# A change to a kernel

A Trainium2 kernel in Tile for eight cores. Each change is traced through the code before it is run; then its result is given, and at the end why.

## The inputs

From the reference program:

~~~python
kernel_name = 'mk_seq_postln_d1_jaxref_r8_5bcde5'
_drawn_inputs = setup_float32
def setup_float32(seed: int=0):
    np.random.seed(seed)
    _w = jnp.asarray
    def _L0_attn_setup():
        import jax, jax.numpy as jnp
        import numpy as np
        HEADS = 64
        DIM_HEAD = 64
        SCALE = DIM_HEAD ** (-0.5)
        EPS = 1e-06
        key = jax.random.key(0)
        ks = jax.random.split(key, 6)
        b, s, dim = (2, 512, 128)
        inner = HEADS * DIM_HEAD
        std = 0.02
        return {'x': jax.random.normal(ks[0], (b, s, dim), dtype=jnp.float32), 'Wq': jax.random.normal(ks[1], (dim, inner), dtype=jnp.float32) * std, 'Wk': jax.random.normal(ks[2], (dim, inner), dtype=jnp.float32) * std, 'Wv': jax.random.normal(ks[3], (dim, inner), dtype=jnp.float32) * std, 'Wo': jax.random.normal(ks[4], (inner, dim), dtype=jnp.float32) * std, 'bo': jnp.zeros((dim,), dtype=jnp.float32)}
    _L0_attn_in = _L0_attn_setup()
    def _L0_ffn_setup():
        import jax, jax.numpy as jnp
        import numpy as np
        BLOCK = 16
        _GRID = jnp.array([0.0, 0.5, 1.0, 1.5, 2.0, 3.0, 4.0, 6.0], dtype=jnp.float32)
        _MID = jnp.array([0.25, 0.75, 1.25, 1.75, 2.5, 3.5, 5.0], dtype=jnp.float32)
        def fp4_quant_dequant(x):
            shape = x.shape
            xb = x.reshape(shape[:-1] + (shape[-1] // BLOCK, BLOCK))
            scale = jnp.max(jnp.abs(xb), axis=-1, keepdims=True) / 6.0
            scale = jnp.maximum(scale, jnp.float32(1e-12))
            xn = xb / scale
            idx = jnp.searchsorted(_MID, jnp.abs(xn))
            q = _GRID[idx] * jnp.sign(xn) * scale
            return q.reshape(shape)
        def fp4_linear(x, w):
            xq = fp4_quant_dequant(x)
            wq = fp4_quant_dequant(w)
            return jnp.einsum('bsk,nk->bsn', xq, wq)
        key = jax.random.key(0)
        k1, k2, k3, k4 = jax.random.split(key, 4)
        H, I = (128, 352)
        x = jax.random.normal(k1, (4, 512, H), dtype=jnp.float32)
        w_gate = jax.random.normal(k2, (I, H), dtype=jnp.float32) * 0.02
        w_up = jax.random.normal(k3, (I, H), dtype=jnp.float32) * 0.02
        w_down = jax.random.normal(k4, (H, I), dtype=jnp.float32) * 0.02
        return {'x': x, 'w_gate': w_gate, 'w_up': w_up, 'w_down': w_down}
    _L0_ffn_in = _L0_ffn_setup()
    _d = {'L0_attn_x': _L0_attn_in['x'], 'L0_attn_Wq': _L0_attn_in['Wq'], 'L0_attn_Wk': _L0_attn_in['Wk'], 'L0_attn_Wv': _L0_attn_in['Wv'], 'L0_attn_Wo': _L0_attn_in['Wo'], 'L0_attn_bo': _L0_attn_in['bo'], 'L0_ffn_w_gate': _L0_ffn_in['w_gate'], 'L0_ffn_w_up': _L0_ffn_in['w_up'], 'L0_ffn_w_down': _L0_ffn_in['w_down']}
    _x0 = _d['L0_attn_x']
    _d['L0_attn_x'] = jax.random.normal(jax.random.fold_in(jax.random.key(0), 1), (32, 256, 128), dtype=_x0.dtype)
    del _x0
    return _d
def setup_float32(seed=0):
    import zlib
    import numpy as np
    out = dict(_drawn_inputs(seed))
    spreads = {'L0_attn_bo': (0.0, 0.1)}
    factors = {'L0_attn_Wk': 5.071, 'L0_ffn_w_gate': 5.777, 'L0_ffn_w_up': 5.683, 'L0_ffn_w_down': 5.703}
    for name, (base, spread) in spreads.items():
        noise = np.random.default_rng([zlib.crc32(name.encode()), seed]).standard_normal(out[name].shape)
        drawn = base * np.exp(spread * noise) if base else spread * noise
        out[name] = jnp.asarray(drawn.astype(out[name].dtype))
    for name, factor in factors.items():
        out[name] = (out[name] * factor).astype(out[name].dtype)
    return out
def setup_inputs():
    return {k: jnp.asarray(v).astype(jnp.bfloat16) for k, v in setup_float32(0).items()}
~~~

## The kernel

This version passes the check below.

~~~python
from contextlib import ExitStack
import concourse.bass as bass
from concourse import masks, mybir
dt = mybir.dt
ACT = mybir.ActivationFunctionType
ALU = mybir.AluOpType
AX = mybir.AxisListType
F32, BF, FH, I32 = dt.float32, dt.bfloat16, dt.float16, dt.int32
NCH = 4
H = 64
GROUPS = [7, 7, 7, 7, 6, 6, 6, 6, 6, 6]
KLAT = 0.21
KSLOT = 10
QB = 1
HB = 1
ACTG = (2, 7)
UNIT = 0.265
PERIOD = 29.0
BIAS = {'K': [-0.74, -0.64, 0.79, 1.66], 'V': [-0.37, 0.43, 0.01, 0.01], 'Q': [3.75, 0.57, 4.9, 3.91], 'M': [1.06, 2.23, 4.03, 2.06], 'F': [0.49, -0.55, 6.48, -0.14], 'N': [0.0, 0.0, 0.0, 0.0]}
QPOOL = ('h0', 'h1', 'w', 'x0', 'x1')
PRW = 0.023
STARVE = 0.005
LA = 0.003
TICK = 3.4133
SWP = 0.276
BON = {'K': -0.3, 'KS': 0.2, 'V': 0.03, 'Q': 0.14, 'A': 0.67, 'W': 0.14, 'F': 0.57, 'WQ': 0.28}
BASE = {'K': -1.41, 'KS': -0.18, 'V': 0.12, 'Q': 0.19, 'A': 1.5, 'W': 2.37, 'F': 3.4, 'WQ': 0.81}
SPAN = {'K': 1.11, 'KS': 0.31, 'V': 0.76, 'Q': 1.03, 'A': 0.85, 'W': 0.29, 'F': 1.31, 'WQ': 0.76}
OFF = {'K': [0, 0, 0, 0], 'KS': [0, 0, 0, 0], 'V': [0, 0, 0, 0], 'Q': [0, 0, 0, 0], 'A': [0, 0, 0, 0], 'W': [0, 0, 0, 0], 'F': [0, 0, -4, 0], 'WQ': [0, 0, 0, 0]}
def T(kind, c, f):
    return (c + BASE[kind] + SPAN[kind] * f) * PERIOD + OFF[kind][c]
def DMA_T(nm, g):
    return {"Wk": (11.75, 11.75, 12.1, 12.1, 12.8, 12.8, 12.8, 12.8), "Wv": (16.4,) * 8, "Wq": (20.9,) * 8}[nm][g] if g < 8 else {"Wk": 14.4, "Wv": 19.3, "Wq": 22.5}[nm]
class Op:
    def __init__(self, options, deps, pr, mode, acq, rel, t0):
        self.options, self.deps, self.pr, self.mode, self.acq, self.rel, self.t0 = options, list(deps), pr, mode, list(acq), list(rel), t0
        self.skip_if = self.allow = self.on_commit = self.on_assign = None
        self.done, self.end, self.eng = False, 0.0, None
class Lazy:
    def __init__(self, f):
        self.f = f
    def __getitem__(self, i):
        return self.f()[i]
class Graph:
    def __init__(self):
        self.ops = []
        self.klast = [0.0]
    def op(self, options, deps, pr, mode=None, acq=(), rel=(), t0=0.0, cols=0, bon=0.0, cons=None, bias=0.0, ni=12, chain=False):
        o = Op(options, deps, pr, mode, acq, rel, t0)
        o.chain = chain
        o.cols, o.bon, o.cons, o.bias, o.ni = cols, bon, cons, bias, ni
        self.ops.append(o)
        return o
    @staticmethod
    def lat(a, b):
        if a == b:
            return {"PE": 0.0, "ACT": 0.05, "DVE": 0.13, "POOL": 0.1}[a]
        return 0.2 if a == "PE" else 0.07 if b == "PE" else 0.12
    def schedule(self, res):
        free = {"PE": 0.0, "ACT": 0.0, "DVE": 0.0, "POOL": 0.0}
        tok = {k: [0.0] * n for k, n in res.items()}
        mode = None
        state, cnt = {-1: 0}, {}
        icnt, hist, bstart = [70], [], {0: 8.0}
        def fetch(i, now):
            b = i // 256
            if b in bstart:
                return bstart[b]
            reach = 0.0
            for k, t in reversed(hist):
                if k <= 256 * b - 64:
                    reach = t
                    break
            return max(bstart[b - 1] + 3.65, reach)
        users = {}
        for o in self.ops:
            o.nd = sum(1 for d in o.deps)
            for d in o.deps:
                users.setdefault(id(d), []).append(o)
        ready = []
        out = []
        work = {"PE": 0.0, "ACT": 0.0, "DVE": 0.0, "POOL": 0.0}
        def assign(o):
            ready.append(o)
            if o.skip_if and o.skip_if():
                return
            cand = [p for p in o.options if not o.allow or o.allow(p[0])]
            now = max([d.end for d in o.deps], default=0.0)
            o.options = [min(cand, key=lambda p: max(now, free[p[0]]) + work[p[0]] + p[1] + (o.bias if p[0] == "DVE" else 0.0))]
            work[o.options[0][0]] += o.options[0][1]
            if o.on_assign:
                o.on_assign(o.options[0][0])
        def finish(o):
            o.done = True
            for u in users.get(id(o), ()):
                u.nd -= 1
                if u.nd == 0:
                    assign(u)
        for o in self.ops:
            if o.nd == 0:
                assign(o)
        left = len(self.ops)
        while left:
            for o in [o for o in ready if o.skip_if and o.skip_if()]:
                ready.remove(o)
                o.eng, o.end = o.deps[0].eng, o.deps[0].end
                finish(o)
                left -= 1
            best = {}
            for o in ready:
                need = {}
                for r in o.acq:
                    need[r] = need.get(r, 0) + 1
                if any(len(tok[r]) < n for r, n in need.items()):
                    continue
                tr = max([sorted(tok[r])[n - 1] for r, n in need.items()], default=0.0)
                for eng, dur, fn in o.options:
                    est = max([free[eng], o.t0, tr] + [d.end + self.lat(d.eng, eng) for d in o.deps] + ([self.klast[0] + KLAT] if eng == "DVE" and o.chain else []))
                    sw = 0.0
                    if eng == "PE":
                        sw = 0.17 if mode and o.mode != mode else 0.0
                        est = max(est, free[eng] + sw, fetch(icnt[0], est))
                    key = self.key(eng, o, est, sw, free, work)
                    if eng not in best or key < best[eng][0]:
                        best[eng] = (key, est, o, dur, fn)
            eng = min(best, key=lambda e: best[e][1])
            _, est, o, dur, fn = best[eng]
            ready.remove(o)
            for r in o.acq:
                tok[r].remove(min(tok[r]))
            o.eng, o.start, o.end = eng, est, est + dur
            if eng == "DVE" and o.chain:
                self.klast[0] = o.end
            work[eng] -= dur
            if eng == "PE":
                mode = o.mode
                hist.append((icnt[0], est))
                b0, b1 = icnt[0] // 256, (icnt[0] + o.ni - 1) // 256
                ft = fetch(icnt[0] + o.ni - 1, est)
                bstart.setdefault(b0, fetch(icnt[0], est))
                bstart.setdefault(b1, ft)
                icnt[0] += o.ni
                t, left_c = est + 0.03, o.cols
                while left_c > 0:
                    k = int(t / TICK)
                    if k not in state:
                        j = k
                        while j - 1 not in state:
                            j -= 1
                        for i in range(j, k + 1):
                            state[i] = (state[i - 1] + 1) if cnt.get(i - 1, 0.0) >= 3060 else 0
                    ghz = (1.2, 2.4, 1.95)[min(state[k], 2)]
                    d = min(left_c / ghz / 1000.0, (k + 1) * TICK - t + 1e-6)
                    cnt[k] = cnt.get(k, 0.0) + d * ghz * 1000.0
                    left_c -= d * ghz * 1000.0 + 1e-3
                    t += d
                o.end = max(t, ft + 0.05 if b1 != b0 else t)
            free[eng] = o.end
            for r in o.rel:
                tok[r].append(o.end + 0.07)
            if o.on_commit:
                o.on_commit(eng)
            out.append((est, len(out), fn))
            finish(o)
            left -= 1
        self.free = free
        return [fn for _, _, fn in sorted(out, key=lambda e: e[:2])]
    def key(self, eng, o, est, sw, free, work):
        if eng == "PE":
            starve = 0.0
            if o.cons:
                starve = max(0.0, min(1.0, (est + o.cons[1] - free[o.cons[0]] - work[o.cons[0]]) / 0.5)) * STARVE
            return (est + (SWP if sw else 0.0) + PRW * o.pr - o.bon - starve, o.pr)
        return (max(est, free[eng] + 0.1), o.pr)
def input_shard_spec():
    return {"L0_attn_x": (("core_a", "core_b", "hbm"), None, None)}
def kernel(tc, ins, outs):
    nc = tc.nc
    ins = {k: v[tuple([slice(None)] * len(v.shape))] for k, v in ins.items()}
    x = ins["L0_attn_x"].flatten_outer_dims()
    out = outs[0][:, :, :].flatten_outer_dims()
    with ExitStack() as st:
        cst = st.enter_context(tc.tile_pool(name="cst", bufs=1))
        big = st.enter_context(tc.tile_pool(name="big", bufs=2))
        wrk = st.enter_context(tc.tile_pool(name="wrk", bufs=2))
        ps = st.enter_context(tc.tile_pool(name="ps", bufs=1, space=bass.MemoryType.PSUM))
        xn = cst.tile([128, NCH, 2, 128], BF, name="xn")
        xv = x[0:768, :].rearrange("(c p u) d -> p c u d", p=128, u=2)
        wst = big.tile([128, 64, 2, 64], FH, name="O", bufs=2)
        wsf = wst[:].rearrange("p a b c -> p (a b c)")
        wraw, wq8, wd8 = wsf[:, 0:1120].bitcast(BF), wsf[:, 1120:1888], wsf[:, 1888:2240].bitcast(BF)
        xr = wsf[:, 4608:4864].bitcast(BF).rearrange("p (h d) -> p h d", h=2)
        bo_b = wsf[:, 4864:4992].bitcast(BF)
        W = {nm: cst.tile([128, 4096], BF, name=nm) for nm in ("Wk", "Wv", "Wq")}
        wup = wsf[:, 4096:4608].bitcast(BF)
        nc.vector.memset(wup, 0.0)
        nc.sync.dma_start(out=xn[:, 0], in_=xv[:, 0])
        def wload(nm, a, b):
            nc.sync.dma_start(out=W[nm][:, a:b], in_=ins["L0_attn_" + nm][:, a:b])
        for a, b in ((0, 512), (512, 1024), (1024, 2048), (2048, 4096)):
            wload("Wk", a, b)
        nc.sync.dma_start(out=xn[:, 1:3], in_=xv[:, 1:3])
        wload("Wv", 0, 2048)
        for k, nm in enumerate(("L0_ffn_w_gate", "L0_ffn_w_up")):
            v = wraw[:, k * 384:(k + 1) * 384].rearrange("p (t d) -> p t d", d=128)
            nc.sync.dma_start(out=v[:, 0:2], in_=ins[nm][0:256, :].rearrange("(t p) d -> p t d", p=128))
            nc.sync.dma_start(out=v[0:96, 2], in_=ins[nm][256:352, :])
        nc.sync.dma_start(out=wraw[:, 768:1120], in_=ins["L0_ffn_w_down"][:, :])
        wload("Wv", 2048, 4096)
        wload("Wq", 0, 2048)
        wload("Wq", 2048, 4096)
        x3 = x[768:1024, :].rearrange("(u r s h) d -> r h s u d", h=2, u=2, r=2)
        for r in range(2):
            for h in range(2):
                nc.sync.dma_start(out=xn[64 * r + 32 * h:64 * r + 32 * h + 32, 3], in_=x3[r, h])
        nc.sync.dma_start(out=xr, in_=x[768:1024, :].rearrange("(q h) d -> q h d", h=2))
        nc.sync.dma_start(out=bo_b, in_=ins["L0_attn_bo"].unsqueeze(0).to_broadcast([128, 128]))
        Wo2 = cst.tile([128, 64, 128], BF, name="Wo2")
        wo = ins["L0_attn_Wo"].rearrange("(i j) n -> i j n", i=64)
        nc.sync.dma_start(out=Wo2[0:64], in_=wo)
        nc.sync.dma_start(out=Wo2[64:128], in_=wo)
        nc.gpsimd.memset(wraw[96:128, 256:384], 0.0)
        nc.gpsimd.memset(wraw[96:128, 640:768], 0.0)
        ident = cst.tile([128, 128], BF, name="ident")
        masks.make_identity(nc, ident[:])
        identf = cst.tile([128, 128], F32, name="identf")
        identh = cst.tile([128, 128], FH, name="identh")
        nc.vector.tensor_copy(out=identh[:], in_=ident[:])
        ident64 = cst.tile([128, 128], FH, name="ident64")
        nc.vector.tensor_scalar(out=ident64[:], in0=ident[:], scalar1=1.0 / 64, scalar2=None, op0=ALU.mult)
        nc.gpsimd.tensor_copy(out=identf[:], in_=ident[:])
        xb = cst.tile([128, NCH, 2, 128], F32, name="xb")
        bob = bo_b.unsqueeze(1)
        def xb_lo():
            nc.gpsimd.tensor_tensor(out=xb[:, 0:3], in0=xn[:, 0:3], in1=bob.unsqueeze(1).to_broadcast([128, 3, 2, 128]), op=ALU.add)
        def xb_hi():
            nc.gpsimd.tensor_tensor(out=xb[:, 3], in0=xr, in1=bob.to_broadcast([128, 2, 128]), op=ALU.add)
        nc.scalar.activation(out=wup[:, 0:2], in_=wup[:, 0:2], func=ACT.Silu)
        epsb = cst.tile([128, 1], F32, name="epsb")
        nc.gpsimd.memset(epsb[:], 8e-6 / 64)
        nhalf = cst.tile([128, 2], F32, name="nhalf")
        nc.gpsimd.memset(nhalf[:], -0.5)
        xT = cst.tile([128, NCH, 2, 128], BF, name="xT")
        ores = [cst.tile([128, 2 if c < NCH - 1 else 1, 128], BF, name=f"ores{c}") for c in range(NCH + 1)]
        WT = {"g": cst.tile([128, 384], FH, name="WgT"), "u": cst.tile([128, 384], FH, name="WuT"), "d": cst.tile([128, 3, 128], BF, name="WdT")}
        g = Graph()
        PE, AC, DV, PO = "PE", "ACT", "DVE", "POOL"
        EN = {DV: nc.vector, PO: nc.gpsimd}
        ST = {}
        def pj(shape, dtype, name, key):
            ST[key] = ps.tile(shape, dtype, name=name, tag="pj", bufs=4)
            return ST[key]
        def xt_pe(c):
            tp = pj([128, 2, 128], BF, "tp", ("tp", c))
            for u in range(2):
                nc.tensor.transpose(tp[:, u], xn[:, c, u], ident[:])
        def warm():
            p = pj([128, 512], F32, "pw", "pw")
            for k in range(4):
                nc.tensor.matmul(p[:], lhsT=wup[:, 0:128], rhs=wup, start=True, stop=True)
        warm0 = g.op([(PE, 1.7, warm)], [], -1.0, mode="A", cols=2048, t0=9.2)
        def warm2():
            for k in range(3):
                nc.tensor.matmul(ST["pw"][:, 0:256], lhsT=wup[:, 0:128], rhs=wup[:, 0:256], start=True, stop=True)
        XT = []
        for c in range(NCH):
            o = g.op([(PE, 0.22, lambda c=c: xt_pe(c))], [], c * 0.1, mode="A", cols=256, acq=["pj"], t0=(10.93, 14.8, 14.8, 25.0)[c])
            if c == 0:
                g.op([(PE, 0.6, warm2)], [o], c * 0.1, mode="A", cols=640)
            XT.append(g.op([(AC, 0.27, lambda c=c: nc.scalar.copy(out=xT[:, c], in_=ST["tp", c][:]))], [o], c * 0.1, rel=["pj"]))
        def proj(wname, c, h0, key):
            p = pj([128, 4, 128], F32, "pj", key)
            for k in range(4):
                w = W[wname][:, (h0 + k) * 64:(h0 + k + 1) * 64]
                for s in range(2):
                    nc.tensor.matmul(p[64 * s:64 * s + 64, k], lhsT=w, rhs=xT[:, c, :, 64 * s:64 * s + 64], start=True, stop=True)
        def relu_dve(out, in_):
            nc.vector.tensor_scalar(out=out, in0=in_, scalar1=0.0, scalar2=None, op0=ALU.max)
        def k_dve(c, o):
            kd = KD[c]
            i = kd.index(o)
            p, acc = ST["K", c, o.g][:], ST["acc", c]
            dst = ST["accb", c][:, len(KA[c])] if i == len(kd) - 1 else acc[:]
            if i == 0:
                relu_dve(dst, p)
            else:
                nc.vector.scalar_tensor_tensor(out=dst, in0=p, scalar=0.0, in1=acc[:], op0=ALU.max, op1=ALU.add)
        def k_act(c, o):
            nc.scalar.activation(out=ST["accb", c][:, KA[c].index(o)], in_=ST["K", c, o.g][:], func=ACT.Relu)
        def k_pe(c, gi, o):
            if ("accb", c) not in ST:
                ST["acc", c] = wrk.tile([128, 4, 128], F32, name="acc", bufs=1)
                ST["accb", c] = wrk.tile([128, KSLOT, 4, 128], FH, name="accb", bufs=1)
            proj("Wk", c, gi * 4, ("K", c, gi))
        NA = {c: 0 for c in range(NCH)}
        KD = {c: [] for c in range(NCH)}
        KA = {c: [] for c in range(NCH)}
        def ks_pe(c):
            accb = ST["accb", c]
            n = len(KA[c]) + (1 if KD[c] else 0)
            kp = pj([128, 128], F32, "kp", ("kp", c))
            for k in range(n):
                for h in range(4):
                    nc.tensor.matmul(kp[:], lhsT=ident64[:], rhs=accb[:, k, h], start=k + h == 0, stop=k == n - 1 and h == 3)
        def ks_red(c):
            ST["ks", c] = wrk.tile([128, 1, 128], FH, name="ks")
            nc.scalar.copy(out=ST["ks", c][:, 0], in_=ST["kp", c][:])
        KS, VE, QE, ATP, WOL = {}, {}, {}, {}, {}
        def add_k(c):
            ev = []
            last = None
            for gi in range(16):
                pr = T("K", c, gi / 16)
                deps = [XT[c]] + ([KS[c - 1]] if c else [])
                o = g.op([(PE, UNIT, lambda c=c, gi=gi: k_pe(c, gi, None))], deps, pr, mode="B", cols=512, ni=16, acq=["pj"], t0=DMA_T("Wk", gi), bon=BON["K"], cons=("ACT", LA))
                e = g.op([], [o], pr, rel=["pj"], bias=BIAS["K"][c])
                e.g = gi
                e.chain = True
                e.options = [(AC, 0.478, lambda c=c, e=e: k_act(c, e)), (DV, 0.602, lambda c=c, e=e: k_dve(c, e))]
                e.on_commit = lambda eng, c=c, e=e: (KA if eng == AC else KD)[c].append(e)
                e.allow = lambda eng, c=c: eng == DV or NA[c] < KSLOT - 1
                e.on_assign = lambda eng, c=c: NA.__setitem__(c, NA[c] + (eng == AC))
                ev.append(e)
            o = g.op([(PE, 2.6, lambda c=c: ks_pe(c))], ev, T("KS", c, 0), mode="A", cols=5120, ni=80, bon=BON["KS"], acq=["pj"])
            KS[c] = g.op([(AC, 0.21, lambda c=c: ks_red(c))], [o], T("KS", c, 1), rel=["pj"])
        def v_alloc(c):
            if ("V", c) not in ST:
                ST["V", c] = big.tile([128, 65, 128], FH, name="V")
            return ST["V", c]
        def q_alloc(c):
            if ("Q", c) not in ST:
                ST["Q", c] = big.tile([128, 128, 64], FH, name="Q")
            return ST["Q", c]
        def ksb(c):
            return ST["ks", c][:].to_broadcast([128, 4, 128])
        def add_v(c):
            free = ATP.get(c - 2, [])
            VE[c] = [g.op([(AC, 0.2, lambda c=c: nc.scalar.copy(out=v_alloc(c)[:, 64:65], in_=ST["ks", c][:])), (PO, 0.35, lambda c=c: nc.gpsimd.tensor_copy(out=v_alloc(c)[:, 64:65], in_=ST["ks", c][:]))], [KS[c]] + free, T("V", c, 0))]
            for gi in range(16):
                pr = T("V", c, gi / 16)
                o = g.op([(PE, UNIT, lambda c=c, gi=gi: proj("Wv", c, gi * 4, ("V", c, gi)))], [XT[c]] + free, pr, mode="B", cols=512, ni=16, acq=["pj"], t0=DMA_T("Wv", gi), bon=BON["V"], cons=("ACT", LA))
                def v_dve(c=c, gi=gi):
                    nc.vector.tensor_tensor(out=v_alloc(c)[:, gi * 4:gi * 4 + 4], in0=ST["V", c, gi][:], in1=ksb(c), op=ALU.mult)
                def v_act(c=c, gi=gi):
                    nc.scalar.copy(out=v_alloc(c)[:, gi * 4:gi * 4 + 4], in_=ST["V", c, gi][:])
                def v_mul(eng, c=c, gi=gi):
                    vs = v_alloc(c)[:, gi * 4:gi * 4 + 4]
                    EN[eng].tensor_tensor(out=vs, in0=vs, in1=ksb(c), op=ALU.mult)
                e = g.op([(AC, 0.478, v_act), (DV, 0.602, v_dve)], [o], pr, rel=["pj"], bias=BIAS["V"][c])
                e.allow = lambda eng, c=c: eng == AC or KS[c].done
                m = g.op([(PO, 1.107, lambda f=v_mul: f(PO)), (DV, 0.34, lambda f=v_mul: f(DV))], [e, KS[c]], pr, bias=BIAS["M"][c])
                m.skip_if = lambda e=e: e.eng == DV
                VE[c].append(m)
        def add_q(c):
            free = ATP.get(c - 2, [])
            QE[c] = []
            for gi in range(16):
                pr = T("Q", c, gi / 16)
                o = g.op([(PE, UNIT, lambda c=c, gi=gi: proj("Wq", c, gi * 4, ("Q", c, gi)))], [XT[c]] + free, pr, mode="B", cols=512, ni=16, acq=["pj"], t0=DMA_T("Wq", gi), bon=BON["Q"], cons=("ACT", LA))
                def dst(c=c, gi=gi):
                    return q_alloc(c)[:, :, gi * 4:(gi + 1) * 4].rearrange("p t h -> p h t")
                QE[c].append(g.op([(AC, 0.478, lambda d=dst, c=c, gi=gi: nc.scalar.activation(out=d(), in_=ST["Q", c, gi][:], func=ACT.Relu)), (DV, 0.602, lambda d=dst, c=c, gi=gi: relu_dve(d(), ST["Q", c, gi][:]))], [o], pr, rel=["pj"], bias=BIAS["Q"][c]))
        ATT = [[(0, 7), (7, 7), (14, 7), (21, 7), (28, 6), (34, 6), (40, 6), (46, 6), (52, 6), (58, 6)],
               [(0, 7), (7, 7), (14, 6), (20, 6), (26, 6), (32, 7), (39, 7), (46, 6), (52, 6), (58, 6)]]
        def at_pe(c, gi):
            if ("O", c) not in ST:
                ST["O", c] = big.tile([128, 64, 2, 64], FH, name="O", bufs=2)
            Q, V = ST["Q", c], ST["V", c]
            s0, n = ATT[c == NCH - 1][gi]
            at = ps.tile([128, 2, 512], F32, name="at", tag="at", bufs=2)
            a4 = at[:, :, 0:455].rearrange("p r (n j) -> p r n j", j=65)
            ST["at", c, gi] = a4
            for s in range(n):
                for r in range(2):
                    for u in range(2):
                        tk = u * 64 + s0 + s
                        nc.tensor.matmul(a4[64 * u:64 * u + 64, r, s], lhsT=Q[64 * r:64 * r + 64, tk], rhs=V[64 * r:64 * r + 64, :, tk], start=True, stop=True)
        def at_n1(c, gi):
            n = ATT[c == NCH - 1][gi][1]
            ST["rc", c, gi] = wrk.tile([128, 2, 7], F32, name="nrm", bufs=4)[:, :, :n]
            nc.vector.tensor_scalar(out=ST["rc", c, gi], in0=ST["at", c, gi][:, :, :n, 64], scalar1=8e-6 / 64, scalar2=None, op0=ALU.add)
        def at_n1a(c, gi):
            n = ATT[c == NCH - 1][gi][1]
            ST["rc", c, gi] = wrk.tile([128, 2, 7], F32, name="nrm", bufs=4)[:, :, :n]
            nc.scalar.activation(out=ST["rc", c, gi], in_=ST["at", c, gi][:, :, :n, 64], func=ACT.Identity, bias=epsb[:], scale=1.0)
        def at_n2(c, gi):
            nc.vector.reciprocal(out=ST["rc", c, gi], in_=ST["rc", c, gi])
        def at_o(c, gi, eng, src):
            s0, n = ATT[c == NCH - 1][gi]
            EN[eng].tensor_tensor(out=ST["O", c][:].rearrange("p j r s -> p r s j")[:, :, s0:s0 + n, :], in0=src, in1=ST["rc", c, gi].unsqueeze(3).to_broadcast([128, 2, n, 64]), op=ALU.mult)
        def at_act(c, gi):
            s0, n = ATT[c == NCH - 1][gi]
            for k in range(n):
                for r in range(2):
                    nc.scalar.activation(out=ST["O", c][:, :, r, s0 + k], in_=ST["at", c, gi][:, r, k, 0:64], func=ACT.Copy, scale=ST["rc", c, gi][:, r, k:k + 1])
        def add_att(c):
            ATP[c] = []
            oe = []
            ofree = WOL.get(c - 2, []) + (wres + xbo if c == 1 else [])
            for gi in range(10):
                pr = T("A", c, gi / 10)
                n = ATT[c == NCH - 1][gi][1]
                o = g.op([(PE, 0.035 * n + 0.03, lambda c=c, gi=gi: at_pe(c, gi))], VE[c] + QE[c] + ofree, pr, mode="C", cols=65 * n, ni=8 * n, bon=BON["A"], cons=("DVE", LA), acq=["at"])
                ATP[c].append(o)
                a2 = g.op([(AC, 0.19, lambda c=c, gi=gi: at_n1a(c, gi)), (DV, 0.08, lambda c=c, gi=gi: at_n1(c, gi))], [o], pr, bias=BIAS['N'][c])
                a2 = g.op([(DV, 0.15, lambda c=c, gi=gi: at_n2(c, gi))], [a2], pr)
                m = g.op([(DV, 0.145 * n, lambda c=c, gi=gi: at_o(c, gi, DV, ST["at", c, gi][:, :, :ATT[c == NCH - 1][gi][1], 0:64]))], [a2], pr, rel=["at"])
                oe.append(m)
                if c == NCH - 1 and gi in ACTG:
                    m.options = [(AC, 0.2 * 2 * n, lambda c=c, gi=gi: at_act(c, gi))]
            return oe
        def wo_pe(c, b):
            if b == 0:
                if c < 2:
                    y = ps.tile([128, 2, 512], F32, name="y", tag="at", bufs=2)
                    ST["y", c] = [y[:, 0, 0:128], y[:, 1, 0:128]]
                else:
                    ST["y", c] = [pj([128, 128], F32, "yu", ("yu", c, u))[:] for u in range(2)]
            y, O = ST["y", c], ST["O", c]
            for j in range(b * 8, b * 8 + 8):
                for u in range(2):
                    nc.tensor.matmul(y[u], lhsT=O[64 * u:64 * u + 64, j].rearrange("p r s -> p (r s)"), rhs=Wo2[64 * u:64 * u + 64, j], start=j == 0, stop=j == 63)
        def wo_half(h, b):
            c = NCH - 1
            if b == 0:
                ST["y3", h] = [pj([128, 64], F32, "yu", ("yu", c, h, u)) for u in range(2)]
            y, O = ST["y3", h], ST["O", c]
            for j in range(b * 8, b * 8 + 8):
                for u in range(2):
                    nc.tensor.matmul(y[u][:], lhsT=Wo2[64 * u:64 * u + 64, j], rhs=O[64 * u:64 * u + 64, j, :, 32 * h:32 * h + 32], start=j == 0, stop=j == 63)
        def wo_cp(h, u):
            if u == 0:
                ST["yT", h] = wrk.tile([128, 128], F32, name="yT", bufs=1)
            nc.scalar.copy(out=ST["yT", h][:, 64 * u:64 * u + 64], in_=ST["y3", h][u][:])
        def wo_xb(h):
            nc.tensor.matmul(pj([128, 128], F32, "yt", ("yt", h))[:], lhsT=identf[:], rhs=xb[:, NCH - 1, h], start=True, stop=False)
        def wo_tr(h):
            nc.tensor.matmul(ST["yt", h][:], lhsT=ST["yT", h][:], rhs=identf[:], start=False, stop=True)
        def add_wo_half(h, oe):
            prev = None
            for b in range(8):
                prev = g.op([(PE, 0.3, lambda b=b: wo_half(h, b))], (oe[5 * h:5 * h + 5] if b == 0 else [prev]), T("W", NCH - 1, (b - 4 * (1 - h)) / 8), mode="W", acq=["pj", "pj"] if b == 0 else [], t0=27.7, cols=512, ni=32, bon=BON["W"])
            cp = [g.op([(AC, 0.12, lambda u=u: wo_cp(h, u))], [prev], T("W", NCH - 1, 1), rel=["pj"]) for u in range(2)]
            x = g.op([(PE, 0.45, lambda: wo_xb(h))], [prev] + xbo, T("W", NCH - 1, 1), mode="A", cols=512, acq=["pj"], bon=BON["F"])
            return g.op([(PE, 0.45, lambda: wo_tr(h))], cp + [x], T("W", NCH - 1, 1), mode="A", cols=512, bon=BON["F"])
        def add_wo(c, oe):
            prev = None
            for b in range(8):
                prev = g.op([(PE, 0.56, lambda c=c, b=b: wo_pe(c, b))], (oe if b == 0 else [prev]), T("W", c, b / 8), mode="W", ni=32, acq=(["at"] if c < 2 else ["pj", "pj"]) if b == 0 else [], t0=27.7, cols=1024, bon=BON["W"])
            WOL[c] = [prev]
            return prev
        def add_quant(tag, n, src, outt, deps, prs, t0=0.0, bias=0.0, half=None, pool=False):
            nb = n // 16
            c1 = n / 960.0
            X = {}
            def s3():
                return src().rearrange("p (b k) -> p b k", k=16)
            def o1():
                X["am"] = wrk.tile([128, nb], F32, name="am" + tag)
                nc.vector.tensor_reduce(out=X["am"][:], in_=s3(), axis=AX.X, op=ALU.max, apply_absolute_value=True)
            def o2():
                X["sc"] = wrk.tile([128, nb], F32, name="sc" + tag)
                nc.vector.tensor_scalar(out=X["sc"][:], in0=X["am"][:], scalar1=(1.0 + 2.0 ** -22) / 6.0, scalar2=1e-12, op0=ALU.mult, op1=ALU.max)
            def o3():
                X["rc"] = wrk.tile([128, nb], F32, name="rc" + tag)
                nc.vector.reciprocal(out=X["rc"][:], in_=X["sc"][:])
            def o4(eng):
                X["v"] = wrk.tile([128, n], F32, name="v" + tag, tag="qv", bufs=QB) if half is None else scr(half)([128, n], F32)
                EN[eng].tensor_tensor(out=X["v"][:, :].rearrange("p (b k) -> p b k", k=16), in0=s3(), in1=X["rc"][:].unsqueeze(2).to_broadcast([128, nb, 16]), op=ALU.mult)
            def o5():
                X["A"] = wrk.tile([128, n], F32, name="A" + tag, tag="qP", bufs=QB) if half is None else scr(half)([128, n], F32)
                nc.scalar.activation(out=X["A"][:, :], in_=X["v"][:, :], func=ACT.Abs, scale=2.0 ** 22 - 4.0)
            def o6():
                X["t"] = wrk.tile([128, n], F32, name="t" + tag, tag="qt", bufs=QB) if half is None else scr(half)([128, n], F32)
                nc.vector.scalar_tensor_tensor(out=X["t"][:, :], in0=X["A"][:, :], scalar=1.5 * 2.0 ** 22, in1=X["v"][:, :], op0=ALU.max, op1=ALU.subtract)
            def o7():
                nc.vector.scalar_tensor_tensor(out=X["v"][:, :], in0=X["A"][:, :], scalar=1.5 * 2.0 ** 22, in1=X["t"][:, :], op0=ALU.max, op1=ALU.subtract)
            def o5b():
                nc.gpsimd.tensor_scalar(out=X["A"][:, :], in0=X["A"][:, :], scalar1=1.5 * 2.0 ** 22, scalar2=None, op0=ALU.max)
            def o6b():
                X["t"] = wrk.tile([128, n], F32, name="t" + tag, tag="qt", bufs=QB)
                nc.gpsimd.tensor_tensor(out=X["t"][:, :], in0=X["A"][:, :], in1=X["v"][:, :], op=ALU.subtract)
            def o7b():
                nc.gpsimd.tensor_tensor(out=X["v"][:, :], in0=X["A"][:, :], in1=X["t"][:, :], op=ALU.subtract)
            def o8(eng):
                o = outt()
                EN[eng].tensor_tensor(out=o.rearrange("p (b k) -> p b k", k=16), in0=X["v"][:, :].rearrange("p (b k) -> p b k", k=16), in1=X["sc"][:].unsqueeze(2).to_broadcast([128, nb, 16]), op=ALU.mult)
            p1 = g.op([(DV, c1 + 0.06, o1)], deps, prs, t0=t0)
            p2 = g.op([(DV, 0.08, o2)], [p1], prs)
            p3 = g.op([(DV, 0.07 + nb * 0.0063, o3)], [p2], prs)
            p4 = g.op([(PO, 0.1 + n * 0.00173, lambda: o4(PO)), (DV, c1 + 0.06, lambda: o4(DV))], [p3], prs, acq=["q"] if half is None else [], bias=bias)
            p5 = g.op([(AC, n / 1200.0 + 0.1, o5)], [p4], prs)
            if pool:
                p5 = g.op([(PO, 0.19 + n * 0.00247, o5b)], [p5], prs)
                p6 = g.op([(PO, 0.14 + n * 0.0021, o6b)], [p5], prs)
                p7 = g.op([(PO, 0.14 + n * 0.0021, o7b)], [p6], prs)
            else:
                p6 = g.op([(DV, c1 + 0.06, o6)], [p5], prs)
                p7 = g.op([(DV, c1 + 0.06, o7)], [p6], prs)
            p8 = g.op([(PO, 0.1 + n * 0.00173, lambda: o8(PO)), (DV, c1 + 0.06, lambda: o8(DV))], [p7], prs, rel=["q"] if half is None else [], bias=bias)
            p8.v_op = p4
            return p8
        def add_weights():
            qs = []
            for k, (k0, k1, o) in enumerate(((0, 384, wq8[:, 0:384]), (384, 768, wq8[:, 384:768]), (768, 1120, wd8[:]))):
                qs.append(add_quant("w%d" % (k // 2), k1 - k0, lambda k0=k0, k1=k1: wraw[:, k0:k1], lambda o=o: o, [], T("WQ", 0, k / 3), t0=17.4, pool="w" in QPOOL))
            res = []
            def gu_t(k):
                tp = pj([128, 384], FH, "tpw", ("tpw", k))
                for t in range(3):
                    nc.tensor.transpose(tp[:, t * 128:(t + 1) * 128], wq8[:, k * 384 + t * 128:k * 384 + (t + 1) * 128], identh[:])
            def d_t():
                tp = pj([128, 3, 128], BF, "tpw", ("tpw", 2))
                for t in range(3):
                    m = 128 if t < 2 else 96
                    nc.tensor.transpose(tp[:m, t], wd8[:, t * 128:t * 128 + m], ident[:])
            def d_c():
                nc.scalar.copy(out=WT["d"][:, 0:2], in_=ST["tpw", 2][:, 0:2])
                nc.scalar.copy(out=WT["d"][:96, 2], in_=ST["tpw", 2][:96, 2])
            pr = T("WQ", 0, 1)
            for k, nm in enumerate("gu"):
                o = g.op([(PE, 0.2, lambda k=k: gu_t(k))], [qs[k]], pr, mode="A", cols=384, acq=["pj"])
                res.append(g.op([(AC, 0.37, lambda k=k, nm=nm: nc.scalar.copy(out=WT[nm][:], in_=ST["tpw", k][:]))], [o], pr, rel=["pj"]))
            o = g.op([(PE, 0.2, d_t)], [qs[2]], pr, mode="A", cols=384, acq=["pj"])
            res.append(g.op([(AC, 0.42, d_c)], [o], pr, rel=["pj"]))
            return res
        def add_ln(X, key, zdep, us, pr, out, deps2=[]):
            n = len(us)
            ops = []
            for u in us:
                def st1(u=u):
                    X["bst", key, u] = wrk.tile([128, 6], F32, name="bst", bufs=4)
                    nc.vector.bn_stats(out=X["bst", key, u][:], in_=X[key][:, u - us[0]])
                def st2(u=u):
                    if ("mv", key) not in X:
                        X["mv", key] = wrk.tile([128, n, 2], F32, name="mv%d" % n, bufs=4)
                    nc.vector.bn_aggr(out=X["mv", key][:, u - us[0]], in_=X["bst", key, u][:])
                a = g.op([(DV, 0.2, st1)], zdep, pr)
                ops.append(g.op([(DV, 0.075, st2)], [a], pr))
            def r1():
                X["rs", key] = wrk.tile([128, n], F32, name="rs%d" % n, bufs=4)
                nc.vector.tensor_scalar(out=X["rs", key][:], in0=X["mv", key][:, :, 1], scalar1=1e-5, scalar2=None, op0=ALU.add)
            def r2():
                nc.gpsimd.tensor_tensor(out=X["rs", key][:], in0=X["rs", key][:], in1=nhalf[:, 0:n], op=ALU.pow)
            r = g.op([(DV, 0.065, r1)], ops, pr)
            r = g.op([(PO, 0.5 + 0.16 * (n - 1), r2)], [r], pr)
            res = []
            nm = r
            if n == 2:
                def r3():
                    X["nm", key] = wrk.tile([128, n], F32, name="nm%d" % n, bufs=2)
                    nc.vector.scalar_tensor_tensor(out=X["nm", key][:], in0=X["mv", key][:, :, 0], scalar=-1.0, in1=X["rs", key][:], op0=ALU.mult, op1=ALU.mult)
                nm = g.op([(DV, 0.065, r3)], [r], pr)
            for u in us:
                def ap(u=u):
                    i = u - us[0]
                    nc.vector.tensor_scalar(out=out(u), in0=X[key][:, i], scalar1=X["mv", key][:, i, 0:1], scalar2=X["rs", key][:, i:i + 1], op0=ALU.subtract, op1=ALU.mult)
                def aa(u=u):
                    i = u - us[0]
                    nc.scalar.activation(out=out(u), in_=X[key][:, i], func=ACT.Identity, scale=X["rs", key][:, i:i + 1], bias=X["nm", key][:, i:i + 1])
                res.append(g.op([(DV, 0.256, ap)] if n == 1 else [(AC, 0.39, aa)], [nm], pr))
            return res
        PV, last = {}, {}
        def scr(half):
            if ("scr", half) not in ST:
                t = big.tile([128, 128, 64], FH, name="Q") if half == 0 else big.tile([128, 65, 128], FH, name="V")
                ST["scr", half] = [t[:].rearrange("p a b -> p (a b)"), 0]
            S = ST["scr", half]
            def new(shape, dtype):
                n = shape[1] * (shape[2] if len(shape) > 2 else 1) * (shape[3] if len(shape) > 3 else 1) * (2 if dtype in (F32, I32) else 1)
                a = S[0][:, S[1]:S[1] + n]
                S[1] += n
                if dtype != FH:
                    a = a.bitcast(dtype)
                if len(shape) == 3:
                    a = a.rearrange("p (a b) -> p a b", a=shape[1])
                if len(shape) == 4:
                    a = a.rearrange("p (a b c) -> p a b c", a=shape[1], b=shape[2])
                return a
            return new
        def wait(ops, key, n=0):
            for o in ops:
                o.deps += PV.get((key, n), [])
        def add_ffn(c, wo_last, wres, us, k, half=None):
            n = len(us)
            X = {}
            u0 = us[0]
            tg = "%d" % n
            pr = lambda i: T("F", c, (i + 0.5 * k) / 10)
            def z_dve():
                X["z"] = wrk.tile([128, n, 128], F32, name="z" + tg, bufs=3 - n)
                for u in us:
                    nc.vector.tensor_tensor(out=X["z"][:, u - u0], in0=ST["y", c][u], in1=xb[:, c, u], op=ALU.add)
            if half is None:
                z = g.op([(DV, 0.4, z_dve)], [wo_last] + xbo, pr(0), rel=(["at"] if c < 2 else ["pj"] * n))
            else:
                X["z"] = Lazy(lambda: ST["yt", half][:].unsqueeze(1))
                z = wo_last
            def x1a(u):
                if "x1" not in X:
                    X["x1"] = wrk.tile([128, n, 128], F32, name="x1" + tg)
                return X["x1"][:, u - u0]
            if n == 2:
                wait([z], "z", n)
            x1 = add_ln(X, "z", [z], us, pr(1), x1a)
            if half is not None:
                x1[-1].rel = ["pj"]
            PV["z", n] = x1
            def xqa():
                if "xq" not in X:
                    X["xq"] = wrk.tile([128, n * 128], FH, name="xq" + tg, bufs=3 - n)
                return X["xq"][:]
            xq = add_quant("x" + tg, n * 128, lambda: X["x1"][:].rearrange("p u d -> p (u d)"), xqa, x1, pr(2), bias=BIAS["F"][c], half=half, pool="x%d" % c in QPOOL)
            def t1():
                X["tp"] = pj([128, n, 128], FH, "tpx", ("tpx", c, k))
                for u in range(n):
                    nc.tensor.transpose(X["tp"][:, u], X["xq"][:, u * 128:(u + 1) * 128], identh[:])
            def t2():
                X["xqT"] = wrk.tile([128, n, 128], FH, name="xqT" + tg, bufs=3 - n)
                nc.scalar.copy(out=X["xqT"][:], in_=X["tp"][:])
            if n == 2:
                wait([xq], "xq", n)
            o = g.op([(PE, 0.1 * n, t1)], [xq], pr(3), mode="A", cols=128 * n, bon=BON["F"], acq=["pj"])
            PV["xq", n] = [o]
            o = g.op([(AC, 0.06 + 0.1 * n, t2)], [o], pr(3), rel=["pj"])
            if n == 2:
                wait([o], "xqT", n)
            PV["xqT", n] = gus = []
            hs = []
            for u in us:
                def gu(u=u):
                    X["ga", u] = pj([128, 352], F32, "ga", ("ga", c, u))
                    X["up", u] = pj([128, 352], F32, "up", ("up", c, u))
                    for nm, w in (("ga", "g"), ("up", "u")):
                        nc.tensor.matmul(X[nm, u][:], lhsT=X["xqT"][:, u - u0], rhs=WT[w][:, 0:352], start=True, stop=True)
                def si(u=u):
                    X["sg", u] = wrk.tile([128, 352], F32, name="sg", bufs=1) if half is None else scr(half)([128, 352], F32)
                    nc.scalar.activation(out=X["sg", u][:, :], in_=X["ga", u][:], func=ACT.Silu)
                def hh(u=u):
                    if "h" not in X:
                        X["h"] = wrk.tile([128, n, 352], F32, name="h" + tg, tag="h", bufs=HB) if half is None else scr(half)([128, n, 352], F32)
                    nc.vector.tensor_tensor(out=X["h"][:, u - u0], in0=X["up", u][:], in1=X["sg", u][:, :], op=ALU.mult)
                a = g.op([(PE, 0.36, gu)], [o] + wres, pr(4), mode="A", cols=704, bon=BON["F"], acq=["pj", "pj"])
                gus.append(a)
                b = g.op([(AC, 0.35, si)], [a], pr(4), rel=["pj"], acq=["sg"] if half is None else [])
                hs.append(g.op([(DV, 0.44, hh)], [b], pr(4), rel=["pj", "sg"] if half is None else ["pj"]))
            if half is None:
                wait(hs, "h")
            def hqa():
                if "hq" not in X:
                    X["hq"] = wrk.tile([128, n, 352], BF, name="hq" + tg, tag="hq", bufs=HB) if half is None else scr(half)([128, n, 352], BF)
                return X["hq"][:, :, :].rearrange("p u d -> p (u d)")
            hq = add_quant("h" + tg, n * 352, lambda: X["h"][:, :, :].rearrange("p u d -> p (u d)"), hqa, hs, pr(5), bias=BIAS["F"][c], half=half, pool="h%d" % c in QPOOL)
            PV["h", 0] = [hq.v_op]
            if half is None:
                wait([hq], "hq")
            def t3():
                X["tph"] = pj([128, 3, n, 128], BF, "tph", ("tph", c, k))
                for u in range(n):
                    for t in range(3):
                        m = 128 if t < 2 else 96
                        nc.tensor.transpose(X["tph"][:m, t, u], X["hq"][:, u, t * 128:t * 128 + m], ident[:])
            def t4():
                X["hqT"] = wrk.tile([128, 3, n, 128], BF, name="hqT" + tg, tag="hqT", bufs=HB) if half is None else scr(half)([128, 3, n, 128], BF)
                nc.scalar.copy(out=X["hqT"][:, 0:2], in_=X["tph"][:, 0:2])
                nc.scalar.copy(out=X["hqT"][:96, 2], in_=X["tph"][:96, 2])
            o = g.op([(PE, 0.22 * n, t3)], [hq], pr(7), mode="A", cols=384 * n, bon=BON["F"], acq=["pj"])
            PV["hq", 0] = [o]
            o = g.op([(AC, 0.12 + 0.31 * n, t4)], [o], pr(7), rel=["pj"])
            if half is None:
                wait([o], "hqT")
            def dn0():
                X["z2"] = pj([128, 1, 128], F32, "dn", ("dn", c, k))
                nc.tensor.matmul(X["z2"][:, 0], lhsT=identf[:], rhs=X["x1"][:, 0], start=True, stop=False)
            def dn1():
                for t in range(3):
                    m = 128 if t < 2 else 96
                    nc.tensor.matmul(X["z2"][:, 0], lhsT=X["hqT"][:m, t, 0], rhs=WT["d"][:m, t], start=False, stop=t == 2)
            def dn():
                X["dn"] = pj([128, n, 128], F32, "dn", ("dn", c, k))
                for u in range(n):
                    for t in range(3):
                        m = 128 if t < 2 else 96
                        nc.tensor.matmul(X["dn"][:, u], lhsT=X["hqT"][:m, t, u], rhs=WT["d"][:m, t], start=t == 0, stop=t == 2)
            def z2():
                X["z2"] = wrk.tile([128, n, 128], F32, name="z2" + tg, bufs=3 - n)
                nc.vector.tensor_tensor(out=X["z2"][:], in0=X["dn"][:], in1=X["x1"][:], op=ALU.add)
            if half is not None:
                d0 = g.op([(PE, 0.45, dn0)], x1 + hs, pr(4), mode="A", cols=512, bon=BON["F"], acq=["pj"])
                o = g.op([(PE, 0.24, dn1)], [o, d0], pr(8), mode="A", cols=384, bon=BON["F"])
                last[c + half] = add_ln(X, "z2", [o], us, pr(9), lambda u: ores[c + half][:, 0])
                last[c + half][-1].rel = ["pj"]
                return
            o = g.op([(PE, 0.24 * n, dn)], [o], pr(8), mode="A", cols=384 * n, bon=BON["F"], acq=["pj"])
            PV["hqT", 0] = [o]
            o = g.op([(DV, 0.07 + 0.135 * n, z2)], [o], pr(8), rel=["pj"])
            if n == 2:
                wait([o], "z2", n)
            last[c] = PV["z2", n] = add_ln(X, "z2", [o], us, pr(9), lambda u: ores[c][:, u])
        xbo = [g.op([(PO, 1.7, xb_lo)], [], 28.0, t0=24.0), g.op([(PO, 0.6, xb_hi)], [], 60.0, t0=24.0)]
        for c in range(NCH):
            add_k(c)
        wres = add_weights()
        for c in range(NCH):
            add_v(c)
            add_q(c)
            oe = add_att(c)
            if c < NCH - 1:
                add_ffn(c, add_wo(c, oe), wres, [0, 1], 0)
            else:
                for h in range(2):
                    add_ffn(c, add_wo_half(h, oe), wres, [0], 1.5 * h, half=h)
        g.last = last
        order = g.schedule({"pj": 4, "at": 2, "q": QB, "sg": 1})
        E = mybir.EngineType
        with tc.manual_schedule(engines={E.PE, E.Activation, E.DVE, E.Pool}):
            for fn in order:
                fn()
        every = [cst.tile([128, 8, 256], BF, name=f"every{i}") for i in range(NCH)]
        ev = [e[:] for e in every[0:3]] + [every[3][:, :, 0:128], every[3][:, :, 128:256]]
        with tc.collective(replica_groups=[list(range(8))], shared_outs=[e[:] for e in every], sems=NCH + 1) as cc:
            for c in range(NCH + 1):
                cc.remote_dma_broadcast_einops(ev[c], ores[c][:].rearrange("p u d -> p (u d)"), remote_sem=cc.sems[c], repeat="R p f -> S p R f")
            for c in range(NCH + 1):
                cc.wait_inc(cc.sems[c], 16, acquire=[ev[c]])
        ov = out.rearrange("(r c p u) d -> c p r (u d)", r=8, c=NCH, p=128)
        for c in range(NCH):
            nc.sync.dma_start(out=ov[c], in_=every[c][:])
~~~

## The check

Each version is built for the chip and then run in the instruction-level simulator with its race detector on. The run must end, and the outputs must be finite and agree with the reference within bounds. A version can fail by a data race, a semaphore race, a deadlock, NaN or inf, wrong values, a read of memory that it has not written, or a refusal by the build. The simulator fills memory that was never written with NaN and refuses most reads of bytes that still belong to an earlier tile. Tile gives a tile its slot at its first write; tiles of one tag take their slots in the order in which the code first writes them, while other ready work may be reordered; a deadlock over slots is found when the kernel is built.

## Change 1, to the kernel above

~~~diff
--- before.py
+++ after.py
@@ -13,20 +13,20 @@
 KSLOT = 10
 QB = 1
 HB = 1
-ACTG = (2, 7)
+ACTG = [3, 4, 8]
 UNIT = 0.265
-PERIOD = 29.0
-BIAS = {'K': [-0.74, -0.64, 0.79, 1.66], 'V': [-0.37, 0.43, 0.01, 0.01], 'Q': [3.75, 0.57, 4.9, 3.91], 'M': [1.06, 2.23, 4.03, 2.06], 'F': [0.49, -0.55, 6.48, -0.14], 'N': [0.0, 0.0, 0.0, 0.0]}
-QPOOL = ('h0', 'h1', 'w', 'x0', 'x1')
-PRW = 0.023
-STARVE = 0.005
-LA = 0.003
+PERIOD = 51.9
+BIAS = {'K': [-1.38, 0.12, -1.23, -0.14], 'V': [-1.75, 6.93, 0.44, 5.47], 'Q': [11.51, 6.02, 6.5, 0.71], 'M': [2.65, 4.3, 10.65, 2.23], 'F': [3.46, 4.81, 4.18, -7.69], 'N': [-7.69, -1.72, 0.48, 3.49]}
+QPOOL = ['h0', 'x0']
+PRW = 0.0142
+STARVE = 0.0019
+LA = 0.0005
 TICK = 3.4133
-SWP = 0.276
-BON = {'K': -0.3, 'KS': 0.2, 'V': 0.03, 'Q': 0.14, 'A': 0.67, 'W': 0.14, 'F': 0.57, 'WQ': 0.28}
-BASE = {'K': -1.41, 'KS': -0.18, 'V': 0.12, 'Q': 0.19, 'A': 1.5, 'W': 2.37, 'F': 3.4, 'WQ': 0.81}
-SPAN = {'K': 1.11, 'KS': 0.31, 'V': 0.76, 'Q': 1.03, 'A': 0.85, 'W': 0.29, 'F': 1.31, 'WQ': 0.76}
-OFF = {'K': [0, 0, 0, 0], 'KS': [0, 0, 0, 0], 'V': [0, 0, 0, 0], 'Q': [0, 0, 0, 0], 'A': [0, 0, 0, 0], 'W': [0, 0, 0, 0], 'F': [0, 0, -4, 0], 'WQ': [0, 0, 0, 0]}
+SWP = 0.0208
+BON = {'K': 2.511, 'KS': -0.162, 'V': -0.661, 'Q': 0.283, 'A': -0.01, 'W': 0.144, 'F': 0.991, 'WQ': -0.479}
+BASE = {'K': -8.241, 'KS': 0.967, 'V': -0.043, 'Q': 0.699, 'A': 1.142, 'W': 3.381, 'F': 4.643, 'WQ': -0.496}
+SPAN = {'K': 3.336, 'KS': 8.321, 'V': 1.069, 'Q': 1.743, 'A': 1.644, 'W': 0.207, 'F': 2.507, 'WQ': 2.724}
+OFF = {'K': [1.13, -46.93, -30.82, 13.89], 'KS': [-28.98, 90.19, -19.67, 6.74], 'V': [5.77, -6.23, -7.61, 12.8], 'Q': [-15.8, -14.0, 7.59, 4.4], 'A': [30.25, 14.27, 8.1, -17.07], 'W': [-17.31, -15.43, -21.25, -36.74], 'F': [10.15, -43.09, 13.38, 81.03], 'WQ': [0, 0, 0, 0]}
 def T(kind, c, f):
     return (c + BASE[kind] + SPAN[kind] * f) * PERIOD + OFF[kind][c]
 def DMA_T(nm, g):
~~~

### Trace

1. The diff, in order.
- `ACTG` goes from (2, 7) to [3, 4, 8]: which groups of chunk 3 use `at_act`, on PSUM tag "at" and tile O.
- `PERIOD`, `BIAS`, `PRW`, `STARVE`, `LA`, `SWP`, `BON`, `BASE`, `SPAN`, `OFF`: numbers read by `T`, `key` and `assign`. They alter issue order and engine choice. No shape or index changes.
- `QPOOL` loses 'h1', 'w' and 'x1': those quantizers take `o6`/`o7` on DVE in place of `o5b`/`o6b`/`o7b` on Pool. Tags qv, qP and qt are touched.

2. `ACTG`. The override is `m.options = [(AC, ..., at_act)]` for `c == NCH - 1 and gi in ACTG`. For chunk 3, `ATT[1]` gives gi 3 = (20, 6), gi 4 = (26, 6) and gi 8 = (52, 6). `at_act` writes `O[:, :, r, s0 + k]` for k 0..5 from `at[:, r, k, 0:64]`, with `rc[:, r, k:k+1]` as scale. That is the same 64 x 2 x 6 region that `at_o` covers. Column 64 (the norm) was read earlier by n1. `rel=["at"]` remains on the op. ScalarE may read PSUM and take a [P,1] scale. `in` works on a list. Closed.

3. `QPOOL`. Is the DVE form the same arithmetic? `o6` computes max(A, 1.5·2^22) − v into t, and `o7` computes max(A, ·) − t into v. The Pool form stores the max into A first, then does the same two subtractions. Operands are F32 SBUF tiles on both. In `o6`, `X["t"]` is `wrk.tile(..., tag="qt", bufs=QB)` when half is None, the same tag and size as in `o6b`. Token "q" is acquired at p4 and released at p8, so one quantizer at a time owns qv/qP/qt. Values and slots agree, and space does not grow.

4. K evacuation. Can the new biases overrun accb? `e.allow` permits ACT only while `NA[c] < 9`, so ACT takes at most 9 of 16, DVE at least 7. `KA` indices run 0..8, and the last DVE partial goes to `len(KA[c])`, at most 9, inside KSLOT = 10. `ks_pe` reads n = len(KA) + 1 slots and depends on all of `ev`, so every slot read is written. `k_dve` takes its index from `KD`, filled in commit order, and emission is sorted by start time, so the DVE chain starts with i = 0. acc and accb have bufs=1, and K of chunk c+1 depends on `KS[c]`. Closed by that dependency.

5. V multiplication by ks. V bias for chunk 1 is 6.93, so nearly all evacuations go to ACT. A DVE evacuation is allowed only when `KS[c].done`. `m` depends on `[e, KS[c]]`, and `skip_if` fires only when e ran on DVE. So each slice is multiplied once. Negative N bias for chunks 0 and 1 favours `at_n1` on DVE, 3.49 for chunk 3 favours `at_n1a` on ACT. Both add 8e-6/64. Values hold.

6. The scheduler must not run out of tokens. Could `best` be empty? `gu` takes two pj. `t2` waits for the previous chunk's `gus`, so gu(1) cannot crowd out gu(0). `wo_pe` for chunk 2 holds two pj until `z`, which waits on x1(1), a chain needing no further pj. The halves hold two yu each, and `wo_cp` frees them without a new pj. With y holding one "at", its `z` needs no further token. No cycle appears.

7. Slots guarded by explicit dependencies: V and Q of chunk c wait on `ATP[c-2]`; O of chunk 1 waits on `wres + xbo` (the wst tile), later ones on `WOL[c-2]`; z, xq, xqT, h, hq and hqT wait through `PV`. The new numbers cannot undo these, because `nd` must reach 0 first.

8. Slots guarded by timing only: `ks` (bufs 2), `x12` (bufs 2), and the `scr` tiles that take a Q or V slot. Is `ks_red(2)` ever emitted before the last multiply of V0? PE key offsets: K0 about 0.0142·(−427) − 2.5 = −8.6; V0 0.7 to 1.5; Q0 0.0 to 1.3; A0 1.3 to 2.5; KS1 0.0142·192 + 0.16 = 2.9. K2 waits on KS1, and V0, Q0 and A0 all sort before KS1. At_pe(0) depends on `VE[0]`. So ks(2) comes well after V0.

9. `ks_red(3)` against the V1 multiplies: after KS1 come 16 K2 units (4.2 us), KS2 (2.6), K3 (4.2) and KS3 (2.6), over 13 us. The 16 multiplies split between Pool (1.1 us) and DVE (0.34 + bias 4.3); Pool gets roughly the first six, the rest go to DVE. They fit, with contention reducing the margin.

10. `scr(0)` takes a third Q slot while Q2 and Q3 may be live. Nothing in `deps` ties it to ATP[2]. Priorities: A2 is 171 + 8.5·gi, A3 is 198 + 8.5·gi, so A3 trails by about three groups even if both are ready. Also V3/Q3 (up to 222 and 287) must finish before A3 starts. After A3 group 4 come eight `wo_half` steps, copies, LN and o1..o3 before `o4` writes, several microseconds. A2's PE reads are over by then. V for half 1 is later still.

11. `x12`: x1(2) needs the slot of x1(0), last read by `z2` of chunk 0. F0's down step has PE key 0.0142·355 − 0.99 = 4.05, behind W2 at 3.52 and most of A3. Can F0 be starved past x1(2)? F0's chain from z(0) is about 22 us, with x0 and h0 on Pool. Between W0 (key 2.1, right after A0) and x1(2) lie K2/KS2, V2/Q2, A1 (10 us of DVE), A2 (10 us), W2 (4.5) and LN, some 35 to 40 us. On DVE, z2(0) at 355 sorts ahead of x1(2) at 371. The order appears to hold, but the printed code does not enforce it; a reversal could be a slot deadlock at build.

12. Data ordering on the chip: Tile adds semaphores from accesses, so a different issue order makes no race; PSUM banks are separate per pj/at tile. Accumulation groups keep start first through op dependencies (`wo_xb` before `wo_tr`, `dn0` before `dn1`), which matches the Trainium skill's PSUM page: the first matmul of a group clears the bits.

13. Weighing: arithmetic, indices and guarded slots are unchanged. The riskiest access is x1(2) over x1(0), closed only by the estimated order in step 11, with no line forcing it. The forecast is a pass, with slot deadlock as the leading alternative.

Verdict before the run: it passes the check (chance of passing: 68 in 100).

### Result

The version deadlocked.

~~~text
concourse.bass_interp.DeadlockException: Deadlock detected!
Tile x12_4240 (needed by I-4241, InstActivation from kernel.py::560) is waiting for a slot of tag 'x12' (without tag= or offset=, a tile's tag is its name) of pool 'wrk' (bufs=2); all of that tag's slots are held by x12_2887, x12_3214.
If the tiles on a line above must be live at the same time, raise bufs= for their tag or give some of them another tag.
Core 0, ins I-4259, InstActivation from kernel.py::385 deadlocked waiting for instruction I-4241, InstActivation from kernel.py::560 to start in instruction I-4259
Core 0, ins I-4276, InstActivation from kernel.py::560 deadlocked waiting for instruction I-4259, InstActivation from kernel.py::385 to start in instruction I-4276
Core 0, ins I-4277, InstReciprocal from kernel.py::387 deadlocked waiting for instruction I-4259, InstActivation from kernel.py::385 to complete in instruction I-4277
Core 0, ins I-4295, InstTensorScalarPtr from kernel.py::475 deadlocked waiting for instruction I-4277, InstReciprocal from kernel.py::387 to start in instruction I-4295
Core 0, ins I-4296, InstActivation from kernel.py::395 deadlocked waiting for instruction I-4277, InstReciprocal from kernel.py::387 to complete in instruction I-4296
Core 0, ins I-4296, InstActivation from kernel.py::395 deadlocked waiting for instruction I-4259, InstActivation from kernel.py::385 to start in instruction I-4296
Core 0, ins I-4296, InstActivation from kernel.py::395 deadlocked waiting for instruction I-4276, InstActivation from kernel.py::560 to start in instruction I-4296
Core 0, ins I-4297, InstActivation from kernel.py::395 deadlocked waiting for instruction I-4277, InstReciprocal from kernel.py::387 to complete in instruction I-4297
Core 0, ins I-4297, InstActivation from kernel.py::395 deadlocked waiting for instruction I-4259, InstActivation from kernel.py::385 to start in instruction I-4297
Core 0, ins I-4297, InstActivation from kernel.py::395 deadl
~~~

## Trying a fix

Step 11 found this fault: x12_4240 is chunk 2's x1, while x12_2887 and x12_3214 are those of chunks 0 and 1; line 560 is likely `aa`. A dependency on chunk 0's `z2` closes it without space. Step 8's other unguarded slots, `ks` and `scr`, receive dependencies too.

~~~diff
--- before.py
+++ after.py
@@ -352,4 +352,6 @@
                 m.skip_if = lambda e=e: e.eng == DV
                 VE[c].append(m)
+            if c + 2 < NCH:
+                KS[c + 2].deps += VE[c]
         def add_q(c):
             free = ATP.get(c - 2, [])
@@ -607,9 +609,11 @@
                 x1[-1].rel = ["pj"]
             PV["z", n] = x1
+            if n == 2:
+                wait(x1, "x1", c)
             def xqa():
                 if "xq" not in X:
                     X["xq"] = wrk.tile([128, n * 128], FH, name="xq" + tg, bufs=3 - n)
                 return X["xq"][:]
-            xq = add_quant("x" + tg, n * 128, lambda: X["x1"][:].rearrange("p u d -> p (u d)"), xqa, x1, pr(2), bias=BIAS["F"][c], half=half, pool="x%d" % c in QPOOL)
+            xq = add_quant("x" + tg, n * 128, lambda: X["x1"][:].rearrange("p u d -> p (u d)"), xqa, x1 + (ATP[c - 1] if half is not None else []), pr(2), bias=BIAS["F"][c], half=half, pool="x%d" % c in QPOOL)
             def t1():
                 X["tp"] = pj([128, n, 128], FH, "tpx", ("tpx", c, k))
@@ -695,4 +699,5 @@
             PV["hqT", 0] = [o]
             o = g.op([(DV, 0.07 + 0.135 * n, z2)], [o], pr(8), rel=["pj"])
+            PV["x1", c + 2] = [o]
             if n == 2:
                 wait([o], "z2", n)
~~~

Chunk 2's two `aa` writes now follow chunk 0's `z2`, the last reader of that x12 tile, so a slot is released first. The dependency sits after `z(2)`, so no pj token is held for it. Chunk 2's `nm2` tile lives longer, but two slots still suffice by the z22 wait. The added edges form no cycle. A later slot fault that the first hid, or a token shortage in the reordered tail, is the remaining risk. Chance of passing: 82 in 100.

The patched version passed the check.

The run confirms that the x12 deadlock is gone; the patched version was not run on a chip. For the check, the patch cures the fault and keeps every retuned number. Chunk 2's x1 writes give up running ahead of chunk 0's `z2`. The `ks` and `scr` edges close slots that no run saw fail, and are not proven alone. Other places to mend are `bst` and `yT`. `bst` has four buffers and no token, and the first write of it in each half of chunk 3 waits on no earlier chunk's or half's reader. `yT` has one buffer, and no token or dependency holds the second half's `wo_cp` behind the first half's `wo_tr`.

## Why change 1 failed

A rotating slot is safe in this list scheduler, whatever the numbers, if a token or a dependency ties the next tile's first write to the old tile's last reader; without one it rests on the order that comes out. `g.schedule` gets tokens for pj, at, q and sg alone, and no `wait(...)` covered x1. Before the change only the order that the old constants produced protected it; `tc.manual_schedule` then holds whatever order comes out.

On a chip. The build stops while the instructions are being ordered, so no program exists and nothing reaches a chip.

The trace in hindsight. Step 11 found the right access and the right weak point, then weighed it wrongly with "On DVE, z2(0) at 355 sorts ahead of x1(2) at 371". For n == 2 the x1 write is `aa` on ACT, so the two never compete on one engine. On ACT and DVE `key` returns `(max(est, free[eng] + 0.1), o.pr)`, so priority only breaks ties. Its own 4.05 against 3.52 pointed to the failure. The down step even sorts behind the whole of A3, whose last group scores about 3.91. Sums of durations could not settle an order that no dependency holds.

Step 8 rightly listed `x12` among the slots guarded by timing only, but its list was not complete: the quantizer's two-buffer `amx2`, `scx2` and `rcx2` also had neither a token nor a dependency on their last readers. In the patched version the edge from chunk 0's `z2` to chunk 2's x1 orders those tags as well. The list also lacked `bst` and `yT`, which the patch leaves to the order that comes out. Step 8 also ordered V0, Q0 and A0 before KS1 by offsets alone, although the PE key adds `est`, so an operation that is not yet ready can be passed. Step 12's semaphore argument does not touch slots.

Smaller errors: step 10's ends of 222 and 287 take f = 1, but the last gi is 15, which gives about 218 for V3 and 281 for Q3. Step 8's upper V0, Q0 and A0 values likewise use f = 1; the last groups give about 1.45, 1.2 and 2.4.

To carry over. When a change retunes the numbers of a list scheduler whose order is then fixed, list every rotating tag with neither a token nor a dependency on its last reader. Give each such tag a dependency or a token. To forecast a version without one, compare the actual key of that reader's chain with the key of the chain that writes the next tile, on the engines that run them.
